# A change to a kernel

A Trainium2 kernel in raw Bass. Each change is traced through the code before it is run; then its result is given, and at the end why.

## The inputs

The reference program's inputs, by name, type and shape:

~~~text
x: float32 [16, 128, 128]
ctx_1024: float32 [16, 128, 128]
fside_BxS2_0: float32 [16, 128]
itok_BxS2_0_7: int32 [16, 128]
mask_BxS2_bf0: bool [16, 128]
L0_attn_w_qkv: float32 [128, 384]
L0_attn_w_out: float32 [128, 128]
L0_xattn_Wq: float32 [128, 128]
L0_xattn_Wk_b: float32 [8, 128, 128]
L0_xattn_Wv_b: float32 [8, 128, 128]
L0_xattn_Wo: float32 [128, 128]
L0_xattn_bo: float32 [128]
L0_ffn_in_proj_w: float32 [384, 128]
L0_ffn_in_proj_b: float32 [384]
L0_ffn_out_proj_w: float32 [128, 128]
L0_ffn_out_proj_b: float32 [128]
L0_ffn_ln1_g: float32 [128]
L0_ffn_ln1_b: float32 [128]
L0_ffn_ln2_g: float32 [128]
L0_ffn_ln2_b: float32 [128]
L0_ffn_wg: float32 [128, 8]
L0_ffn_w1: float32 [8, 128, 512]
L0_ffn_b1: float32 [8, 512]
L0_ffn_w2: float32 [8, 512, 128]
L0_ffn_b2: float32 [8, 128]
~~~

## The kernel

This version passes the check below. Parts that the changes do not touch are left out, as marked.

~~~python
import numpy as np
import concourse.bass as bass
from concourse import mybir
from contextlib import ExitStack
B, S, D = 16, 128, 128
H, HD = 16, 8
NBUCKET = 8
MH, MHD = 4, 32
E, FF = 8, 512
CAP = B * S // E
EPS = 1e-5
MASKED = float(2 ** 100)
QUADS = 4
T = 2 * B
PERIODS = range(-3, T + 6)
# ... lines 16 to 32 stand in the diff
    nloads = [0]
    NPOS = S // B
    st = ExitStack()
    with st:
        def sb(name, shape, dt=f32):
            return st.enter_context(nc.sbuf_tensor(name, shape, dt))
# ... lines 39 to 42 left out
        wq_sb = sb("wq_sb", [128, D])
        wkv_sb = sb("wkv_sb", [128, NBUCKET, 2 * D])
# ... lines 45 to 50 left out
        wg_sb = sb("wg_sb", [128, E])
# ... lines 52 to 55 left out
        ident = sb("ident", [128, 128])
        causal = sb("causal", [128, 2, QUADS, 128], bf16)
        ident_bf = sb("ident_bf", [128, 128], bf16)
        samepos = sb("samepos", [128, 128], bf16)
        before = sb("before", [128, 128], bf16)
        ones_bf = sb("ones_bf", [128, 128], bf16)
        rank = sb("rank", [128, B, E])
# ... lines 63 to 72 stand in the diff
        padT_words = sb("padT_words", [128, B // 4], mybir.dt.int32)
        negpadT = sb("negpadT", [128, B])
        y1T = sb("y1T", [128, B, S])
# ... lines 76 to 82 stand in the diff
        veps = sb("veps", [128, 1])
        minus_half = sb("minus_half", [128, 1])
# ... lines 85 to 92 stand in the diff
        negsel = sb("negsel", [128, QUADS, S], f32r)
        p_sb = sb("p_sb", [128, 2, QUADS, QUADS, S])
        m_sb = sb("m_sb", [128, 2, QUADS, QUADS])
        pT = sb("pT", [128, 2, QUADS, QUADS, S])
        oT = sb("oT", [128, 2, 2 * S])
        rden = sb("rden", [128, H])
        o_sb = sb("o_sb", [128, 2, D])
        ofT = sb("ofT", [128, S])
        loop_room = p_sb[:, :, :, :, :].rearrange("p u j r k -> p (u j r k)")
# ... lines 102 to 119 stand in the diff
        ve16 = sb("ve16", [128, B])
        half16 = sb("half16", [128, B])
        rs16 = sb("rs16", [128, B])
        spare = wkv_sb[:, :, :].rearrange("p e n -> p (e n)")
# ... lines 124 to 133 left out
        kept = over_wkv(B * E, E)
        keptT = over_wkv(128)
        crep = over_wkv(D)
        b1w2 = over_wkv(E * D, D)
# ... lines 138 to 156 stand in the diff
            f_sum f_drec f_divided f_pT_done f_pT_copied f_pv_done aT_ready f_proj_done z_ready w_ready y1_ready
            y1T_done y1T_copied logits_done route_step shifted gexp_ready pick_ready gate_ready place_done
            kept_ready keptT_done keptT_copied cblk_ready xb_ready hot_done gated ffn_done out_rows""".split()
        assert len(names) == len(set(names))
        s = {n: sem(n) for n in names}
        sT_done = [s["sT_0"], s["sT_1"], s["sT_2"], s["sT_3"]]
        block = st.enter_context(nc.Block())
        def bcast(v):
            return v.unsqueeze(2).broadcast_to([128, B, E])
        def group(g):
            return slice(32 * g, 32 * g + 32)
        def v_slots(t):
# ... lines 169 to 188 stand in the diff
            sp.dma_start(padT_words[:, :], padT).then_inc(s["times_in"], 16)
            sp.dma_start(wq_sb[:, :], wq).then_inc(s["xw_in"], 16)
            sp.dma_start(w_out_sb[:, 1, :], wo).then_inc(s["xw_in"], 16)
            sp.dma_start(bo_rows[:, :], bo.partition_broadcast(128)).then_inc(s["xw_in"], 16)
            loads = [(w1t_sb[:, :, :, :], w1t.rearrange("e (c p) d -> p e c d", p=128)),
                     (w2_sb[:, :, :, :], w2.rearrange("e (c p) d -> p e c d", p=128)),
# ... lines 195 to 209 stand in the diff
                  .then_inc(s["stored"], 16)
# ... lines 211 to 216 stand in the diff
            dve.memset(m_pad[:, :], 0.0).then_inc(s["ones_ready"], 1)
            dve.memset(vaug, 0.0).then_inc(s["ones_ready"], 1)
# ... lines 219 to 222 left out
            dve.wait_ge(s["consts_in"], 48)
# ... lines 224 to 245 left out
            def norm_rows(t):
# ... lines 247 to 249 left out
                dve.tensor_scalar(xn[:, :], x_sb[:, t % B, :], mv[:, 0:1], rstd[:, :],
                                  ALU.subtract, ALU.mult).then_inc(s["xn_ready"], 1)
            def spread(dst, rows):
                return dve.tensor_tensor(dst, rows.unsqueeze(1).broadcast_to([128, QUADS, S]),
                                         heads[:, 0, :].unsqueeze(2).broadcast_to([128, QUADS, S]), ALU.mult)
# ... lines 255 to 264 stand in the diff
                spread(kTm[:, t % 2, :, :], keysT(t)).then_inc(s["kTm_ready"], 1)
            def queries_by_head(t):
                dve.wait_ge(s["qk_copied"], t + 1)
                if t >= 2:
                    for g in range(QUADS):
                        dve.wait_ge(sT_done[g], t - 1)
                spread(qTm[:, t % 2, :, :], qk_sb[:, t % 2, 0, :]).then_inc(s["qTm_ready"], 1)
# ... lines 272 to 281 left out
            def divide(t):
# ... lines 283 to 288 left out
                dve.tensor_tensor(o_sb[:, t % 2, :].rearrange("p (h d) -> p h d", d=HD), o16[:, :, 0:HD],
                                  rden[:, :].unsqueeze(2).broadcast_to([128, H, HD]),
                                  ALU.mult).then_inc(s["o_ready"], 1)
            def residual(t):
                if t >= B:
                    dve.wait_ge(s["bo_added"], t - B + 1)
# ... lines 295 to 308 stand in the diff
                                  ALU.mult, ALU.add).then_inc(s["negpad_ready"], 1)
                dve.tensor_scalar(negpadT[:, :], padT_words[:, :].bitcast(mybir.dt.uint8), MASKED, -MASKED,
                                  ALU.mult, ALU.add).then_inc(s["negpad_ready"], 1)
                dve.wait_ge(s["negpad_ready"], 2)
            def cross_masks(b):
                dve.scalar_tensor_tensor(xmask[:, b, :], tk[:, b, :], tq[:, b:b + 1], negpad[:, b, :],
                                         ALU.is_le, ALU.mult).then_inc(s["xmask_ready"], 1)
                dve.tensor_scalar(xmaskT[:, b, :], tk[:, b, :], tq[:, b:b + 1], negpadT[:, b:b + 1],
                                  ALU.is_ge, ALU.mult).then_inc(s["xmaskT_ready"], 1)
# ... lines 318 to 330 left out
            for p in PERIODS:
# ... lines 332 to 359 left out
                if p == B - 4:
# ... lines 361 to 371 stand in the diff
                    cross_masks(p - 3)
                if live(p + 1):
                    maxima(p + 1)
            for i in range(4):
                dve.wait_ge(s["qk_done"], 2 * i + 2)
                if i % 2 == 0:
                    dve.wait_ge(s["kblk_zeroed"], i // 2 + 1)
                for j in range(MH - 1):
                    rows = slice(MHD * j, MHD * (j + 1))
# ... lines 381 to 474 left out
        def _(pool):
            pool.wait_ge(s["ones_ready"], 8)
            def norm_power(t):
                pool.wait_ge(s["veps_ready"], t + 1)
                if t >= 1:
# ... lines 480 to 498 stand in the diff
                    pool.wait_ge(s["xw_in"], 48)
                pool.wait_ge(s["xn_ready"], t + 1)
                rows = x_sb[:, t % B, :]
                pool.tensor_tensor(rows, rows, bo_rows[:, :], ALU.add).then_inc(s["bo_added"], 1)
# ... lines 503 to 506 left out
            for p in PERIODS:
                if live(p + 3):
# ... lines 509 to 527 stand in the diff
            pool.wait_ge(s["y0_ready"], B)
            pool.tensor_tensor(x_sb[:, :, :], x_sb[:, :, :], ln_rows[:, 3, :].unsqueeze(1).broadcast_to([128, B, D]),
                               ALU.add).then_inc(s["xb_ready"], 1)
            pool.wait_ge(s["f_xT_done"], B)
            pool.tensor_tensor(y0, y0, ob_rows[:, :].unsqueeze(1).broadcast_to([128, B, D]), ALU.add)\
# ... lines 533 to 552 left out
        def _(act):
# ... lines 554 to 569 left out
            def exp_group(t, g):
# ... lines 571 to 573 left out
                act.activation(pT[:, t % 2, g, :, :], quad[4 + g], ACT.Exp).then_inc(s["exped"], 1)
            def copy_heads(t):
# ... lines 576 to 578 left out
                act.copy(oT[:, t % 2, :], bank[4][:, 0:2 * S]).then_inc(s["oT_copied"], 1)
            def copy_qk(t):
                act.wait_ge(s["qkv_done"], t + 1)
# ... lines 582 to 592 stand in the diff
                if t >= 3:
# ... lines 594 to 608 stand in the diff
            for p in PERIODS:
                if live(p):
                    turn_max(p)
                if live(p + 2):
# ... lines 613 to 618 stand in the diff
                if live(p - 1):
                    copy_heads(p - 1)
                if live(p + 2):
# ... lines 622 to 629 stand in the diff
                    y0T_copy(p - Y0_TURN)
            act.wait_ge(s["ffn_w_in"], 16 * nloads[0])
            act.wait_ge(s["w_ffq_ready"], 2)
            for i in range(4):
# ... lines 634 to 636 left out
                rows = slice(MHD * (MH - 1), MHD * MH)
# ... lines 638 to 644 left out
            for m in range(B + 4):
                if m < B:
                    act.wait_ge(s["f_least_ready"], m + 1)
                    for r in range(QUADS):
                        ins = act.activation(p_sb[:, (m // 4) % 2, m % 4, r, :], quad[m % 4][:, r, :], ACT.Exp,
# ... lines 650 to 665 left out
            for b in range(B):
                act.wait_ge(s["y1T_done"], b + 1)
                act.copy(y1T[:, b, :], bank[4 + b % 2][:, 0:128]).then_inc(s["y1T_copied"], 1)
                if b in (1, 9):
                    half = b // 9
# ... lines 671 to 682 left out
        def _(pe):
# ... lines 684 to 696 left out
            def turn_o(t):
# ... lines 698 to 700 left out
                for i in range(2):
                    mm = pe.transpose(bank[3][:, S * i:S * (i + 1)], oT[:, t % 2, S * i:S * (i + 1)], ident[:, :])
# ... lines 703 to 714 left out
            def scores_by_key(t):
                pe.wait_ge(s["qTm_ready"], t + 1)
                if t >= 1:
                    pe.wait_ge(s["exped"], 4 * t)
                if t >= 2:
# ... lines 720 to 728 stand in the diff
                    pe.wait_ge(s["f_xT_copied"], t - Y0_TURN)
                if t >= B:
                    pe.wait_ge(s["xmaskT_ready"], t - B + 1)
# ... lines 732 to 741 left out
            def less_max(t):
                pe.wait_ge(s["mT_copied"], t + 1)
                for j in range(QUADS):
                    for g in range(QUADS):
                        mm = pe.matmul(quad[4 + g][:, j, :], negsel[group(g), j, :], mT[group(g), :],
# ... lines 747 to 749 left out
            def scores_by_query(t):
                pe.wait_ge(s["kTm_ready"], t + 1)
                if t == 0:
                    pe.wait_ge(s["consts_in"], 48)
                if t >= B:
                    pe.wait_ge(s["xmask_ready"], t - B + 1)
                for g in (0, 1, 3, 2):
                    if g == 0 and t >= 1:
# ... lines 758 to 763 stand in the diff
                        pe.wait_ge(s["resid_done"], t - 3)
                    if t >= B:
                        pe.matmul(quad[g], ident_bf[:, :],
                                  xmask[:, t - B, :].unsqueeze(1).broadcast_to([128, QUADS, S]),
# ... lines 768 to 774 left out
            def weighted_sum(t):
# ... lines 776 to 780 left out
                for i in range(2):
                    for w in range(2):
                        for c in range(QUADS):
                            h = 8 * i + 2 * c + w
                            mm = pe.matmul(quad[4][32 * c:32 * c + 32, i, :], vaug[:, t % 3, h, :],
                                           pT[:, t % 2, h // 4, h % 4, :], start=(w == 0), stop=(w == 1),
                                           skip_group_check=True)
                mm.then_inc(s["pv_done"], 1)
            def project_qkv(t):
                pe.wait_ge(s["xnT_copied"], t + 1)
                if t >= 2:
                    pe.wait_ge(s["exped"], 4 * (t - 2) + 2)
                elif t == 1:
                    pe.wait_ge(s["qk_copied"], 1)
# ... lines 795 to 797 left out
                if t < B:
                    for a in range(2):
# ... lines 800 to 806 stand in the diff
                if t == 0:
                    pe.wait_ge(s["attn_w_in"], 16)
                if t == B:
# ... lines 810 to 827 stand in the diff
                else:
                    pe.wait_ge(s["m_copied"], i)
                pe.wait_ge(s["exped"], min(4 * p + 4, 4 * T))
                for e in range(2 * i, 2 * i + 2):
                    for c in range(FC):
                        mm = pe.matmul(quad[7][:, e % 2, :], w1t_sb[:, e, c, :], w2_sb[:, e, c, :],
                                       start=(c == 0), stop=(c == FC - 1))
                mm.then_inc(s["m_done"], 1)
            def y0T_turn(b, p):
                pe.wait_ge(s["y0_ready"], b + 1)
                pe.wait_ge(s["exped"], min(4 * p + 3, 4 * T))
                if b >= 1:
                    pe.wait_ge(s["f_xT_copied"], b)
                pe.transpose(bank[6][:, 0:128], y0[:, b, :], ident[:, :]).then_inc(s["f_xT_done"], 1)
            for p in PERIODS:
                if live(p):
# ... lines 844 to 849 stand in the diff
                    turn_heads(p - 3)
# ... lines 851 to 858 left out
                if live(p - 1):
# ... lines 860 to 867 stand in the diff
                    y0T_turn(p - Y0_TURN, p)
# ... lines 869 to 871 left out
            pe.wait_ge(s["oT_copied"], T)
            pe.wait_ge(s["resid_done"], T)
            pe.wait_ge(s["o_ready"], T)
            pe.wait_ge(s["mT_copied"], T)
            pe.wait_ge(s["exped"], 4 * T)
            for i in range(4):
# ... lines 878 to 884 left out
                for g in range(4 * i, 4 * i + 4):
                    mm = pe.matmul(quad[4 + i][:, g % 4, :], y0T[:, g, :], inw_sb[:, 2 * D:3 * D],
# ... lines 887 to 892 left out
            for m in range(B + 4):
                if m < B:
# ... lines 895 to 898 left out
                    pe.matmul(quad[m % 4], qT[:, m, :], kblk(slice(0, 128), m, 1)[:, 0], start=False, stop=True,
                              skip_group_check=True).then_inc(s["f_s_done"], 1)
                n = m - 3
                if 0 <= n < B:
# ... lines 903 to 905 left out
                    for r in range(QUADS):
                        mm = pe.transpose(quad[4 + n % 2][:, r, :], p_sb[:, (n // 4) % 2, n % 4, r, :], ident[:, :])
                    mm.then_inc(s["f_pT_done"], 1)
                n = m - 4
                if n >= 0:
# ... lines 911 to 914 left out
                    for j in range(MH):
                        mm = pe.matmul(quad[6 + i % 2][MHD * j:MHD * (j + 1), n % 4, :],
# ... lines 917 to 954 left out
            for k in range(1, B):
                mm = pe.matmul(bank[7][:, k * E:B * E], ones_bf[:, :], picks[:, 0:(B - k) * E],
# ... lines 957 to 963 left out
            for m in range(B + 1):
                if m < B:
                    if m >= 2:
                        pe.wait_ge(s["gated"], m - 1)
                    for e in range(E):
                        row = m * E + e
                        mm = pe.matmul(quad[2 * (m % 2) + e // 4][:, e % 4, :],
# ... lines 971 to 983 left out
def kernel(**inputs):
# ... lines 985 to 988 left out
    a = {k: _np.asarray(v) for k, v in inputs.items()}
    import ml_dtypes
    bf = ml_dtypes.bfloat16
# ... lines 992 to 1001 stand in the diff
        "w_out": a["L0_attn_w_out"],
        "wq": a["L0_xattn_Wq"],
        "wkv": _np.concatenate([a["L0_xattn_Wk_b"], a["L0_xattn_Wv_b"]], axis=2),
        "wo": a["L0_xattn_Wo"],
# ... lines 1006 to 1023 left out
        "c_causal": _np.stack([_np.stack([_np.where(flip * (32 * c + p[:, None] % 32 - p) >= 0, 0.0, -MASKED)
                                          for c in range(4)], axis=1) for flip in (1, -1)], axis=1).astype(bf),
        "c_samepos": _np.where(p[:, None] % 8 == p[None, :] % 8, 0.0, MASKED).astype(bf),
        "c_before": (p[:, None] < p[None, :]).astype(bf),
# ... lines 1028 to 1033 stand in the diff
    arrays = {k: _np.ascontiguousarray(v) for k, v in arrays.items()}
    nc = _bacc.Bacc("TRN2", target_bir_lowering=False, num_devices=1)
# ... lines 1036 to 1041 stand in the diff
~~~

## The check

Each version is built for the chip and then run in the instruction-level simulator with its race detector on. The run must end, and the outputs must be finite and agree with the reference within bounds. A version can fail by a data race, a semaphore race, a deadlock, NaN or inf, wrong values, a read of memory that it has not written, or a refusal by the build. The simulator fills memory that was never written with NaN and refuses most reads of bytes that still belong to an earlier tile.

## Change 1, to the kernel above

~~~diff
--- before.py
+++ after.py
@@ -16,17 +16,18 @@
 Y0_STATS, Y0_ROWS, Y0_TURN = 20, 21, 22
 def live(t):
     return 0 <= t < T
-def kv_halves(p):
-    if p < 3:
-        return []
-    double = range(4, 15, 2)
-    first = p - 3 + sum(d < p for d in double)
-    return [n for n in range(first, first + 1 + (p in double)) if n < 2 * B]
-KV_PERIOD = {n: p for p in PERIODS for n in kv_halves(p)}
-def decoder_kernel(nc, x, ctxT, fside, fsideT, itok, pad, padT, w_qkv, w_out, wq, wkv, wo, bo,
+SORT_TILES = 23
+SORT_GROUP = 3
+SORT_GROUPS = 8
+SORT_FROM = 5
+def sort_group(p):
+    return p - SORT_FROM if 0 <= p - SORT_FROM < SORT_GROUPS else None
+def tiles_of(i):
+    return range(SORT_GROUP * i, min(SORT_GROUP * (i + 1), SORT_TILES))
+def decoder_kernel(nc, x, ctx, fside, fsideT, itokT, pad, padT, w_qkv, w_out, wq, wkv, wo, bo,
                    inw, inb, ow, ob, g1, be1, g2, be2, wg, w1t, b1t, w2, b2,
                    c_ident, c_ident_bf, c_heads, c_causal, c_samepos, c_before, c_rank,
-                   c_batchof, c_pick_expert, out):
+                   c_batchof, c_pick_expert, c_sort, ctx_sorted, kv_sorted, out):
     f32, f32r, bf16 = mybir.dt.float32, mybir.dt.float32r, mybir.dt.bfloat16
     ALU, ACT, AX = mybir.AluOpType, mybir.ActivationFunctionType, mybir.AxisListType
     FC = FF // 128
@@ -63,10 +64,13 @@
         batchof = sb("batchof", [128, B])
         heads = sb("heads", [128, 2, QUADS])
         x_sb = sb("x_sb", [128, B, D])
-        ctx_sb = sb("ctx_sb", [128, B, S])
-        itok_i = sb("itok_i", [128, B, S], mybir.dt.int32)
-        itok_bf = sb("itok_bf", [128, B, S], bf16)
-        onehot = sb("onehot", [128, B, NBUCKET, S], bf16)
+        ctx_sb = sb("ctx_sb", [128, B, D])
+        y0 = sb("y0", [128, B, D])[:, :, :]
+        room = sb("room", [128, 4 * B * S])
+        itokT_i = sb("itokT_i", [128, B], mybir.dt.int32)
+        sort_c = sb("sort_c", [128, 112])
+        slot_i = sb("slot_i", [128, B], mybir.dt.int32)
+        tile_bucket = sb("tile_bucket", [128, 24], mybir.dt.int32)
         tk = sb("tk", [128, B, S])
         tq = sb("tq", [128, B])
         pad_words = sb("pad_words", [128, B, S // 4], mybir.dt.int32)
@@ -76,7 +80,7 @@
         both_masks = y1T[:, :, :].rearrange("p b s -> p (b s)").bitcast(bf16)\
             .rearrange("p (a b s) -> p a b s", a=2, b=B)
         xmask, xmaskT = both_masks[:, 0], both_masks[:, 1]
-        negpad = itok_i[:, :, :].rearrange("p b s -> p (b s)").bitcast(bf16)[:, 0:B * S]\
+        negpad = y0[:, :, :].rearrange("p b s -> p (b s)").bitcast(bf16)[:, 0:B * S]\
             .rearrange("p (b s) -> p b s", b=B)
         stats = sb("stats", [128, 6])
         mv = sb("mv", [128, 2])
@@ -85,8 +89,8 @@
         rstd = sb("rstd", [128, 1])
         xn = sb("xn", [128, D])
         xnT = sb("xnT", [128, S])
-        cm = sb("cm", [128, 2, NBUCKET, S])
-        kv_sb = sb("kv_sb", [128, 2, B, D])
+        kv_sb = sb("kv_sb", [128, B, 2 * D])
+        mexp = sb("mexp", [128, E, D])
         qk_sb = sb("qk_sb", [128, 2, 2, S])
         m_pad = sb("m_pad", [128, 128])
         mT = sb("mT", [128, S], f32r)
@@ -102,18 +106,33 @@
         kTm, qTm = (loop_room[:, 1024 * i:1024 * (i + 1)].rearrange("p (u j k) -> p u j k", u=2, j=QUADS)
                     for i in range(2))
         vaug = loop_room[:, 2048:3584].rearrange("p (u h c) -> p u h c", u=3, h=H)
-        free = onehot[:, :, :, :].rearrange("p b e s -> p (b e s)").bitcast(f32)
-        spans = [free[:, i * B * S:(i + 1) * B * S].rearrange("p (b s) -> p b s", b=B) for i in range(4)]
+        spans = [room[:, i * B * S:(i + 1) * B * S].rearrange("p (b s) -> p b s", b=B) for i in range(4)]
         y0T, qT, z16, aT = spans
-        y0 = itok_i[:, :, :].bitcast(f32)
+        srt = room[:, 0:3072].rearrange("p (t d) -> p t d", d=D)
+        kv_stage = room[:, 3072:4608].rearrange("p (u t n) -> p u t n", u=2, t=SORT_GROUP)
+        srtT = room[:, 4608:4992].rearrange("p (t k) -> p t k", k=S)
+        zeros = room[:, 4992:5120]
+        counted = room[:, 5120:5256]
+        hotT = room[:, 5256:5320].bitcast(bf16).rearrange("p (b e) -> p b e", e=NBUCKET)
+        bucket_sums = room[:, 5320:5324].bitcast(bf16)
+        itok_f = room[:, 5324:5340]
+        over = room[:, 5340:5468].rearrange("p (e i) -> p e i", e=NBUCKET)
+        ntiles, first, beyond = (room[:, 5468 + 8 * i:5476 + 8 * i] for i in range(3))
+        earlier = room[:, 5492:5556].rearrange("p (e f) -> p e f", e=NBUCKET)
+        spot = room[:, 5556:5684].rearrange("p (b e) -> p b e", e=NBUCKET)
+        slot_f = room[:, 5684:5700]
+        passed = room[:, 5700:5892].rearrange("p (t e) -> p t e", e=NBUCKET)
+        bucket_f = room[:, 5892:5916]
+        bucket_no = sort_c[:, 0:8]
+        steps_of_128 = sort_c[:, 8:24]
+        before_e = sort_c[:, 24:88].rearrange("p (e f) -> p e f", e=NBUCKET)
+        tile_no = sort_c[:, 88:112]
         y1 = tk[:, :, :]
         vM = ctx_sb[:, :, :]
         prod = pT[:, :, :, :, :].rearrange("p u j r q -> p u (j r q)")[:, :, 0:E * D]\
             .rearrange("p u (e d) -> p u e d", e=E)
-        mexp = cm[:, 0, :, :]
         cblk = p_sb[:, 0, :, :, :].rearrange("p j r k -> p (j r) k")
-        pick_expert = itok_bf[0:E, :, :].rearrange("p b s -> p (b s)").bitcast(f32)\
-            .rearrange("p (e r) -> p e r", e=E)
+        pick_expert = sb("pick_expert", [E, E, 128])
         pick_all = sb("pick_all", [E, 128])
         st16 = sb("st16", [128, B, 6])
         mv16 = sb("mv16", [128, B, 2])
@@ -138,19 +157,19 @@
         keptT_bf = sb("keptT_bf", [128, 128], bf16)
         pick_bf = sb("pick_bf", [128, B, E], bf16)
         def kblk(rows, g, n):
-            half = (kv_sb[rows, :, :, :].rearrange("p a b c -> p (a b c)"),
+            half = (kv_sb[rows, :, :].rearrange("p b n -> p (b n)"),
                     w1t_sb[rows, :, :, :].rearrange("p a b c -> p (a b c)"))[g // 8]\
                 .rearrange("p (g j s) -> p g j s", g=B // 2, j=MH)
             return half[:, g % 8:g % 8 + n]
         ps = st.enter_context(nc.psum_tensor("ps", [128, 8, 512], f32))
         bank = [ps[:, i, :] for i in range(8)]
         quad = [b.rearrange("p (r k) -> p r k", r=QUADS) for b in bank]
-        names = """ident_in consts_in itok_in wkv_in times_in x_in x_rest_in wqkv_in attn_w_in ctx_in xw_in
+        names = """ident_in consts_in sort_in zeros_ready zero_rows sort_step counting counts_done counts_copied slots_ready
+            buckets_ready scattered sorted_in wkv_in srtT_done srtT_copied kvs_done kvs_copied kvs_stored kv_in times_in x_in x_rest_in wqkv_in attn_w_in ctx_in xw_in
             ffn_w_in ones_ready wq_ready w_ffq_ready bn_step veps_ready pow_done xn_ready xT_done xnT_copied
             qkv_done qk_copied v_copied v_placed kTm_ready qTm_ready s_low s_high max_low max_high mT_done
             mT_copied sT_0 sT_1 sT_2 sT_3 exped pv_done oT_copied oTT_done den_done o_ready fT_done
-            fT_copied proj_done resid_done bo_added itok_ready onehot_step negpad_ready xmask_ready
-            xmaskT_ready cm_ready kv_done kv_copied
+            fT_copied proj_done resid_done bo_added negpad_ready xmask_ready xmaskT_ready
             stored m_done m_copied cb_done b1w2_ready crep_done
             crep_copied st_step mv_step ve_ready rs_ready y0_ready y0_biased f_xT_done f_xT_copied
             qk_done qT_ready kblk_zeroed k_ready k_last_ready v_done v_ready f_s_done f_least_ready f_exped
@@ -169,20 +188,24 @@
             pairs = vaug[:, t % 3, :, :].rearrange("p h c -> p (h c)").rearrange("p (m c) -> p m c", c=64)
             return bass.AP(pairs.tensor, pairs.offset, [list(pairs.ap[0]), [64, H // 2], [48, 2], [1, HD]])
         def keysT(t):
-            return kv_sb[:, 0, t - B, :] if t >= B else qk_sb[:, t % 2, 1, :]
+            return qk_sb[:, t % 2, 1, :]
         @block.sync
         def _(sp):
             sp.dma_start(x_sb[:, 0:4, :], x[0:4].rearrange("b s d -> s b d")).then_inc(s["x_in"], 16)
             sp.dma_start(w_qkv_sb[:, :], w_qkv).then_inc(s["wqkv_in"], 16)
             sp.dma_start(ident[:, :], c_ident).then_inc(s["ident_in"], 16)
             sp.dma_start(heads[:, :, :], c_heads).then_inc(s["consts_in"], 16)
+            sp.dma_start(itokT_i[:, :], itokT).then_inc(s["sort_in"], 16)
+            sp.dma_start(sort_c[:, :], c_sort).then_inc(s["sort_in"], 16)
+            sp.dma_start(before[:, :], c_before).then_inc(s["sort_in"], 16)
             sp.dma_start(causal[:, :, :, :], c_causal).then_inc(s["consts_in"], 16)
             sp.dma_start(ident_bf[:, :], c_ident_bf).then_inc(s["consts_in"], 16)
             sp.dma_start(x_sb[:, 4:B, :], x[4:B].rearrange("b s d -> s b d")).then_inc(s["x_rest_in"], 16)
             sp.dma_start(w_out_sb[:, 0, :], w_out).then_inc(s["attn_w_in"], 16)
-            sp.dma_start(itok_i[:, :, :], itok.partition_broadcast(128)).then_inc(s["itok_in"], 16)
-            sp.dma_start(ctx_sb[:, :, :], ctxT.rearrange("b d s -> d b s")).then_inc(s["ctx_in"], 16)
-            sp.dma_start(wkv_sb[:, :, :], wkv.rearrange("e d n -> d e n")).then_inc(s["wkv_in"], 16)
+            sp.dma_start(ctx_sb[:, :, :], ctx.rearrange("b s d -> s b d")).then_inc(s["ctx_in"], 16)
+            sp.wait_ge(s["zeros_ready"], 1)
+            sp.dma_start(ctx_sorted.rearrange("(t p) d -> p t d", p=128),
+                         zeros.unsqueeze(1).broadcast_to([128, 24, D])).then_inc(s["zero_rows"], 16)
             sp.dma_start(tk[:, :, :], fside.partition_broadcast(128)).then_inc(s["times_in"], 16)
             sp.dma_start(tq[:, :], fsideT).then_inc(s["times_in"], 16)
             sp.dma_start(pad_words[:, :, :], pad.partition_broadcast(128)).then_inc(s["times_in"], 16)
@@ -195,15 +218,34 @@
                      (b1t_sb[:, :, :], b1t.rearrange("(c p) e -> p c e", p=128)), (b2_sb[:, :], b2),
                      (inw_sb[:, :], inw), (inb_col[:, :], inb), (ow_sb[:, :], ow),
                      (ob_rows[:, :], ob.partition_broadcast(128)),
-                     (wg_sb[:, :], wg), (samepos[:, :], c_samepos), (before[:, :], c_before),
+                     (wg_sb[:, :], wg), (samepos[:, :], c_samepos),
                      (rank[:, :, :], c_rank), (batchof[:, :], c_batchof),
                      (pick_all[:, :], c_pick_expert[:, E, :])]
             loads += [(ln_rows[:, i, :], v.partition_broadcast(128)) for i, v in enumerate((g1, be1, g2, be2))]
             for dst, src in loads:
                 sp.dma_start(dst, src).then_inc(s["ffn_w_in"], 16)
-            sp.wait_ge(s["onehot_step"], 4 * NBUCKET)
-            sp.dma_start(pick_expert, c_pick_expert[:, 0:E, :]).then_inc(s["ffn_w_in"], 16)
+            sp.dma_start(pick_expert[:, :, :], c_pick_expert[:, 0:E, :]).then_inc(s["ffn_w_in"], 16)
             nloads[0] = len(loads) + 1
+            def bucket_weights(i):
+                for t in tiles_of(i):
+                    e = sp.value_load(tile_bucket[0:1, t:t + 1], min_val=0, max_val=NBUCKET - 1)
+                    sp.dma_start(wkv_sb[:, t % 8, :], wkv[bass.ds(e, 1), :, :].rearrange("o d n -> d (o n)"))\
+                      .then_inc(s["wkv_in"], 16)
+            sp.wait_ge(s["buckets_ready"], 1)
+            bucket_weights(0)
+            bucket_weights(1)
+            sp.wait_ge(s["scattered"], 16 * B)
+            for i in range(SORT_GROUPS):
+                n = len(tiles_of(i))
+                rows = ctx_sorted[384 * i:384 * i + 128 * n].rearrange("(t p) d -> p t d", p=128)
+                sp.dma_start(srt[:, SORT_GROUP * i:SORT_GROUP * i + n, :], rows).then_inc(s["sorted_in"], 16)
+            for i in range(SORT_GROUPS):
+                n = len(tiles_of(i))
+                sp.wait_ge(s["kvs_copied"], 2 * i + n - 1)
+                rows = kv_sorted[384 * i:384 * i + 128 * n].rearrange("(t p) n -> p t n", p=128)
+                sp.dma_start(rows, kv_stage[:, i % 2, 0:n, :]).then_inc(s["kvs_stored"], 16)
+                if i + 2 < SORT_GROUPS:
+                    bucket_weights(i + 2)
             for i in range(B // 2):
                 sp.wait_ge(s["out_rows"], 2 * i + 2)
                 sp.dma_start(out[2 * i:2 * i + 2].rearrange("b s d -> s b d"), y0[:, 2 * i:2 * i + 2, :])\
@@ -211,6 +253,7 @@
             sp.wait_ge(s["stored"], 16 * (B // 2))
         @block.vector
         def _(dve):
+            dve.memset(zeros, 0.0).then_inc(s["zeros_ready"], 1)
             dve.memset(minus_half[:, :], -0.5).then_inc(s["ones_ready"], 1)
             dve.memset(half16[:, :], -0.5).then_inc(s["ones_ready"], 1)
             dve.memset(ones_bf[:, :], 1.0).then_inc(s["ones_ready"], 1)
@@ -255,10 +298,7 @@
             def keys_by_head(t):
                 if t == 0:
                     dve.wait_ge(s["consts_in"], 48)
-                if t < B:
-                    dve.wait_ge(s["qk_copied"], t + 1)
-                else:
-                    dve.wait_ge(s["kv_copied"], 2 * (t - B) + 1)
+                dve.wait_ge(s["qk_copied"], t + 1)
                 if t >= 2:
                     dve.wait_ge(s["s_low"], 2 * t - 2)
                     dve.wait_ge(s["s_high"], 2 * t - 2)
@@ -295,14 +335,43 @@
                 dve.wait_ge(s["proj_done"], t + 1)
                 rows = x_sb[:, t % B, :]
                 dve.tensor_tensor(rows, rows, bank[2][:, 128:256], ALU.add).then_inc(s["resid_done"], 1)
-            def one_hots(i, e0, e1):
-                if i == 0 and e0 == 0:
-                    dve.wait_ge(s["itok_in"], 16)
-                    dve.tensor_copy(itok_bf[:, :, :], itok_i[:, :, :]).then_inc(s["itok_ready"], 1)
-                    dve.wait_ge(s["itok_ready"], 1)
-                for e in range(e0, e1):
-                    dve.tensor_scalar(onehot[:, 4 * i:4 * i + 4, e, :], itok_bf[:, 4 * i:4 * i + 4, :],
-                                      float(e), None, ALU.is_equal).then_inc(s["onehot_step"], 1)
+            def bucket_hots():
+                dve.wait_ge(s["sort_in"], 48)
+                dve.tensor_copy(itok_f, itokT_i[:, :]).then_inc(s["sort_step"], 1)
+                dve.wait_ge(s["sort_step"], 1)
+                dve.tensor_tensor(hotT, itok_f.unsqueeze(2).broadcast_to([128, B, NBUCKET]),
+                                  bucket_no.unsqueeze(1).broadcast_to([128, B, NBUCKET]), ALU.is_equal)\
+                   .then_inc(s["counting"], 1)
+                dve.wait_ge(s["counting"], 1)
+                dve.tensor_reduce(over[:, :, 0], hotT.rearrange("p b e -> p e b"), AX.X, ALU.add)\
+                   .then_inc(s["sort_step"], 1)
+                dve.wait_ge(s["sort_step"], 2)
+                dve.tensor_copy(bucket_sums, over[:, :, 0]).then_inc(s["counting"], 1)
+            def bucket_slots():
+                done = [2]
+                def settle(ins):
+                    done[0] += 1
+                    ins.then_inc(s["sort_step"], 1)
+                    dve.wait_ge(s["sort_step"], done[0])
+                dve.wait_ge(s["counts_copied"], 1)
+                settle(dve.tensor_tensor(over, counted[:, 128:136].unsqueeze(2).broadcast_to([128, NBUCKET, 16]),
+                                         steps_of_128.unsqueeze(1).broadcast_to([128, NBUCKET, 16]), ALU.is_gt))
+                settle(dve.tensor_reduce(ntiles, over, AX.X, ALU.add))
+                settle(dve.tensor_tensor(earlier, ntiles.unsqueeze(1).broadcast_to([128, NBUCKET, NBUCKET]),
+                                         before_e, ALU.mult))
+                settle(dve.tensor_reduce(first, earlier, AX.X, ALU.add))
+                settle(dve.tensor_tensor(beyond, first, ntiles, ALU.add))
+                settle(dve.tensor_scalar(first, first, 128.0, None, ALU.mult))
+                settle(dve.tensor_tensor(spot, counted[:, 0:128].rearrange("p (b e) -> p b e", e=NBUCKET),
+                                         first.unsqueeze(1).broadcast_to([128, B, NBUCKET]), ALU.add))
+                settle(dve.tensor_tensor(spot, spot, hotT, ALU.mult))
+                settle(dve.tensor_reduce(slot_f, spot, AX.X, ALU.add))
+                dve.tensor_copy(slot_i[:, :], slot_f).then_inc(s["slots_ready"], 1)
+                settle(dve.tensor_tensor(passed, beyond.unsqueeze(1).broadcast_to([128, 24, NBUCKET]),
+                                         tile_no.unsqueeze(2).broadcast_to([128, 24, NBUCKET]), ALU.is_le))
+                settle(dve.tensor_reduce(bucket_f, passed, AX.X, ALU.add))
+                dve.tensor_scalar(tile_bucket[:, :], bucket_f, float(NBUCKET - 1), None, ALU.min)\
+                   .then_inc(s["buckets_ready"], 1)
             def pad_masks():
                 dve.wait_ge(s["times_in"], 64)
                 dve.tensor_scalar(negpad, pad_words[:, :, :].bitcast(mybir.dt.uint8), MASKED, -MASKED,
@@ -361,11 +430,10 @@
                     dve.wait_ge(s["xw_in"], 48)
                     dve.tensor_scalar(wq_sb[:, :], wq_sb[:, :], HD ** -0.5, None, ALU.mult)\
                        .then_inc(s["wq_ready"], 1)
-                if p in (1, 2):
-                    one_hots(0, 4 * p - 4, 4 * p)
-                if p in (4, 5, 10, 11, 16, 17):
-                    half = p % 6 - 4
-                    one_hots(p // 6 + 1, 4 * half, 4 * half + 4)
+                if p == -2:
+                    bucket_hots()
+                if p == 0:
+                    bucket_slots()
                 if p == 3:
                     pad_masks()
                 if 0 <= p - 3 < B:
@@ -480,19 +548,22 @@
                     pool.wait_ge(s["xn_ready"], t)
                 pool.tensor_tensor(rstd[:, :], veps[:, :], minus_half[:, :], ALU.pow)\
                     .then_inc(s["pow_done"], 1)
-            def bucket_ctx(b):
-                pool.wait_ge(s["onehot_step"], NBUCKET * (b // 4 + 1))
+            def scatter_ctx(b):
                 if b == 0:
                     pool.wait_ge(s["ctx_in"], 16)
-                if b >= 2:
-                    pool.wait_ge(s["kv_done"], 2 * b - 2)
-                pool.tensor_tensor(cm[:, b % 2, :, :], onehot[:, b, :, :],
-                                   ctx_sb[:, b, :].unsqueeze(1).broadcast_to([128, NBUCKET, S]),
-                                   ALU.mult).then_inc(s["cm_ready"], 1)
+                    pool.wait_ge(s["zero_rows"], 16)
+                    pool.wait_ge(s["slots_ready"], 1)
+                pool.indirect_dma_start(ctx_sorted[:, :], bass.IndirectOffsetOnAxis(slot_i[:, b:b + 1], 0),
+                                        ctx_sb[:, b, :], None).then_inc(s["scattered"], 16)
+            def gather_kv(b):
+                if b == 0:
+                    pool.wait_ge(s["kvs_stored"], 16 * SORT_GROUPS)
+                pool.indirect_dma_start(kv_sb[:, b, :], None, kv_sorted[:, :],
+                                        bass.IndirectOffsetOnAxis(slot_i[:, b:b + 1], 0)).then_inc(s["kv_in"], 16)
             def v_place(t):
-                pool.wait_ge(s["kv_copied"], 2 * (t - B) + 2)
+                pool.wait_ge(s["kv_in"], 16 * (t - B + 1))
                 pool.wait_ge(s["pv_done"], t - 2)
-                pool.tensor_copy(v_slots(t), kv_sb[:, 1, t - B, :].rearrange("p (m w d) -> p m w d", w=2, d=HD))\
+                pool.tensor_copy(v_slots(t), kv_sb[:, t - B, D:2 * D].rearrange("p (m w d) -> p m w d", w=2, d=HD))\
                     .then_inc(s["v_placed"], 1)
             def add_bo(t):
                 if t == B:
@@ -509,19 +580,20 @@
                     norm_power(p + 3)
                 if 0 <= p - Y0_STATS < B:
                     y0_power(p - Y0_STATS)
-                for b in range(B):
-                    if p == KV_PERIOD[2 * b] - 1:
-                        bucket_ctx(b)
+                if 1 <= p < 4:
+                    for b in range(5 * p - 5, 5 * p if p < 3 else B):
+                        scatter_ctx(b)
+                if SORT_FROM + SORT_GROUPS <= p < SORT_FROM + SORT_GROUPS + 8:
+                    for b in range(2):
+                        gather_kv(2 * (p - SORT_FROM - SORT_GROUPS) + b)
                 if B <= p + 1 < T:
                     v_place(p + 1)
                 if B <= p + 3 < T:
                     add_bo(p + 3)
                 if p == T:
-                    pool.wait_ge(s["kTm_ready"], T)
                     pool.wait_ge(s["v_placed"], B)
-                    for g in range(QUADS):
-                        pool.wait_ge(sT_done[g], T)
-                    pool.memset(kv_sb[:, :, :, :], 0.0).then_inc(s["kblk_zeroed"], 1)
+                    pool.wait_ge(s["qkv_done"], T)
+                    pool.memset(kv_sb[:, :, :], 0.0).then_inc(s["kblk_zeroed"], 1)
             pool.wait_ge(s["m_done"], 4)
             pool.memset(w1t_sb[:, :, :, :], 0.0).then_inc(s["kblk_zeroed"], 1)
             pool.wait_ge(s["ffn_w_in"], 16 * nloads[0])
@@ -582,11 +654,8 @@
                 if t >= 2:
                     act.wait_ge(s["qTm_ready"], t - 1)
                     act.wait_ge(s["kTm_ready"], t - 1)
-                if t < B:
-                    act.copy(qk_sb[:, t % 2, :, :], bank[5][:, 0:2 * S].rearrange("p (a k) -> p a k", a=2))\
-                       .then_inc(s["qk_copied"], 1)
-                else:
-                    act.copy(qk_sb[:, t % 2, 0, :], bank[5][:, 0:S]).then_inc(s["qk_copied"], 1)
+                act.copy(qk_sb[:, t % 2, :, :], bank[5][:, 0:2 * S].rearrange("p (a k) -> p a k", a=2))\
+                   .then_inc(s["qk_copied"], 1)
             def place_v(t):
                 if t == 0:
                     act.wait_ge(s["ones_ready"], 8)
@@ -594,15 +663,29 @@
                     act.wait_ge(s["pv_done"], t - 2)
                 act.copy(v_slots(t), bank[5][:, 2 * S:3 * S].rearrange("p (m w d) -> p m w d", w=2, d=HD))\
                    .then_inc(s["v_copied"], 1)
-            def kv_copy(n, slot):
-                act.wait_ge(s["kv_done"], n + 1)
-                act.copy(kv_sb[:, n % 2, n // 2, :], bank[7 - slot][:, 0:S]).then_inc(s["kv_copied"], 1)
+            def copy_counts():
+                act.wait_ge(s["counts_done"], 1)
+                act.copy(counted, bank[7][:, 0:136]).then_inc(s["counts_copied"], 1)
+            def copy_sorted(i):
+                n = len(tiles_of(i))
+                act.wait_ge(s["srtT_done"], i + 1)
+                if i >= 1:
+                    act.wait_ge(s["kvs_done"], 2 * i)
+                act.copy(srtT[:, 0:n, :], quad[1][:, 1:1 + n, :]).then_inc(s["srtT_copied"], 1)
+            def kvs_copy(i):
+                if i >= 2:
+                    act.wait_ge(s["kvs_stored"], 16 * (i - 1))
+                act.wait_ge(s["kvs_done"], 2 * i + 1)
+                act.copy(kv_stage[:, i % 2, 0:2, :], bank[6].rearrange("p (t n) -> p t n", t=2))\
+                   .then_inc(s["kvs_copied"], 1)
+                act.wait_ge(s["kvs_done"], 2 * i + 2)
+                n = len(tiles_of(i))
+                if n > 2:
+                    act.copy(kv_stage[:, i % 2, 2, :], bank[7][:, 0:2 * D]).then_inc(s["kvs_copied"], 1)
             def expert_copy(i):
                 act.wait_ge(s["m_done"], i + 1)
                 act.copy(mexp[:, 2 * i:2 * i + 2, :], quad[7][:, 0:2, :]).then_inc(s["m_copied"], 1)
             def y0T_copy(b):
-                if b == 0:
-                    act.wait_ge(s["cm_ready"], B // 4)
                 act.wait_ge(s["f_xT_done"], b + 1)
                 act.copy(y0T.rearrange("p g (b j) -> p g b j", j=NPOS)[:, :, b, :],
                          bank[6][:, 0:128].rearrange("p (g j) -> p g j", j=NPOS)).then_inc(s["f_xT_copied"], 1)
@@ -613,6 +696,10 @@
                     turn_xn(p + 2)
                 if live(p - 3):
                     turn_heads(p - 3)
+                if p == -1:
+                    copy_counts()
+                if sort_group(p) is not None:
+                    copy_sorted(sort_group(p))
                 if live(p):
                     for g in range(QUADS):
                         exp_group(p, g)
@@ -622,8 +709,8 @@
                     copy_qk(p + 2)
                     if p + 2 < B:
                         place_v(p + 2)
-                for slot, n in enumerate(kv_halves(p)):
-                    kv_copy(n, slot)
+                if sort_group(p) is not None:
+                    kvs_copy(sort_group(p))
                 if T - 3 <= p < T + 1:
                     expert_copy(p - (T - 3))
                 if 0 <= p - Y0_TURN < B:
@@ -720,9 +807,10 @@
                     pe.wait_ge(s["oT_copied"], t - 1)
                 pe.wait_ge(s["qk_copied"], min(t + 2, T))
                 pe.wait_ge(s["v_copied"], min(t + 2, B))
-                kv_now = sum(len(kv_halves(p)) for p in range(t))
-                if kv_now:
-                    pe.wait_ge(s["kv_copied"], kv_now)
+                if t == 0:
+                    pe.wait_ge(s["counts_copied"], 1)
+                if sort_group(t - 1) is not None:
+                    pe.wait_ge(s["kvs_copied"], 2 * sort_group(t - 1) + len(tiles_of(sort_group(t - 1))) - 1)
                 if t > T - 3:
                     pe.wait_ge(s["m_copied"], t - (T - 3))
                 if t > Y0_TURN:
@@ -758,6 +846,8 @@
                         pe.wait_ge(s["mT_copied"], t)
                     if g == 1:
                         pe.wait_ge(s["xnT_copied"], min(t + 2, T))
+                        if sort_group(t - 1) is not None:
+                            pe.wait_ge(s["srtT_copied"], sort_group(t - 1) + 1)
                     if g == 3 and t >= 3:
                         pe.wait_ge(s["o_ready"], t - 2)
                     if g == 2 and t >= 4:
@@ -800,7 +890,9 @@
                         pe.matmul(quad[5][:, a, :], w_qkv_sb[:, a * D:(a + 1) * D], xnT[:, :], start=True, stop=True)
                     mm = pe.matmul(quad[5][:, 2, :], xnT[:, :], w_qkv_sb[:, 2 * D:3 * D], start=True, stop=True)
                 else:
-                    mm = pe.matmul(quad[5][:, 0, :], wq_sb[:, :], xnT[:, :], start=True, stop=True)
+                    pe.matmul(quad[5][:, 0, :], wq_sb[:, :], xnT[:, :], start=True, stop=True)
+                    pe.wait_ge(s["kv_in"], 16 * (t - B + 1))
+                    mm = pe.transpose(quad[5][:, 1, :], kv_sb[:, t - B, 0:D], ident[:, :])
                 mm.then_inc(s["qkv_done"], 1)
             def project_out(t):
                 pe.wait_ge(s["fT_copied"], t + 1)
@@ -810,18 +902,33 @@
                     pe.wait_ge(s["xw_in"], 48)
                 pe.matmul(bank[2][:, 128:256], ofT[:, :], w_out_sb[:, t // B, :], start=True, stop=True)\
                   .then_inc(s["proj_done"], 1)
-            def bucket_kv(n, slot, p):
-                b = n // 2
-                if n == 0:
-                    pe.wait_ge(s["wkv_in"], 16)
-                pe.wait_ge(s["cm_ready"], b + 1)
-                pe.wait_ge(s["exped"], 4 * p + 4)
-                for e in range(NBUCKET):
-                    w = wkv_sb[:, e, (n % 2) * D:(n % 2 + 1) * D]
-                    ctx = cm[:, b % 2, e, :]
-                    lhsT, rhs = (ctx, w) if n % 2 else (w, ctx)
-                    mm = pe.matmul(bank[7 - slot][:, 0:S], lhsT, rhs, start=(e == 0), stop=(e == NBUCKET - 1))
-                mm.then_inc(s["kv_done"], 1)
+            def count_buckets():
+                pe.wait_ge(s["counting"], 2)
+                hots = hotT.rearrange("p b e -> p (b e)")
+                pe.matmul(bank[7][:, 0:128], before[:, :], hots, start=True, stop=False, skip_group_check=True)
+                for k in range(1, B):
+                    pe.matmul(bank[7][:, k * NBUCKET:128], ones_bf[:, :], hots[:, 0:128 - k * NBUCKET],
+                              start=False, stop=(k == B - 1), skip_group_check=True)
+                pe.matmul(bank[7][:, 128:136], ones_bf[:, :], bucket_sums, start=True, stop=True,
+                          skip_group_check=True).then_inc(s["counts_done"], 1)
+            def turn_sorted(i):
+                pe.wait_ge(s["sorted_in"], 16 * (i + 1))
+                for a, t in enumerate(tiles_of(i)):
+                    mm = pe.transpose(quad[1][:, 1 + a, :], srt[:, t, :], ident[:, :])
+                mm.then_inc(s["srtT_done"], 1)
+            def sorted_kv(i, p):
+                pe.wait_ge(s["srtT_copied"], i + 1)
+                tiles = tiles_of(i)
+                pe.wait_ge(s["wkv_in"], 16 * (tiles[-1] + 1))
+                for a, t in enumerate(tiles):
+                    if a != 1:
+                        pe.wait_ge(s["exped"], 4 * p + 3 + a // 2)
+                    where = bank[6 + a // 2][:, (a % 2) * 2 * D:(a % 2 + 1) * 2 * D]
+                    mm = pe.matmul(where, srtT[:, a, :], wkv_sb[:, t % 8, :], start=True, stop=True)
+                    if a == 1:
+                        mm.then_inc(s["kvs_done"], 2 if len(tiles) == 2 else 1)
+                    if a == 2:
+                        mm.then_inc(s["kvs_done"], 1)
             def experts(i, p):
                 if i == 0:
                     pe.wait_ge(s["ffn_w_in"], 16 * nloads[0])
@@ -844,6 +951,8 @@
                     turn_max(p)
                 if live(p + 2):
                     turn_xn(p + 2)
+                if sort_group(p) is not None:
+                    turn_sorted(sort_group(p))
                 if live(p - 2):
                     turn_o(p - 2)
                 if live(p - 3):
@@ -860,8 +969,10 @@
                     weighted_sum(p - 1)
                 if live(p + 2):
                     project_qkv(p + 2)
-                for slot, n in enumerate(kv_halves(p)):
-                    bucket_kv(n, slot, p)
+                if p == -2:
+                    count_buckets()
+                if sort_group(p) is not None:
+                    sorted_kv(sort_group(p), p)
                 if T - 3 <= p < T + 1:
                     experts(p - (T - 3), p)
                 if 0 <= p - Y0_TURN < B:
@@ -992,10 +1103,10 @@
     p = _np.arange(128)
     arrays = {
         "x": a["x"],
-        "ctxT": a["ctx_1024"].transpose(0, 2, 1),
+        "ctx": a["ctx_1024"],
         "fside": a["fside_BxS2_0"],
         "fsideT": a["fside_BxS2_0"].T,
-        "itok": a["itok_BxS2_0_7"],
+        "itokT": a["itok_BxS2_0_7"].T,
         "pad": a["mask_BxS2_bf0"].view(_np.int32),
         "padT": _np.ascontiguousarray(a["mask_BxS2_bf0"].T).view(_np.int32),
         "w_qkv": a["L0_attn_w_qkv"],
@@ -1028,6 +1139,9 @@
         "c_rank": _np.broadcast_to(_np.arange(E, 0, -1, dtype=_np.float32), (128, B, E)),
         "c_batchof": (p[:, None] // E == _np.arange(B)[None, :]).astype(_np.float32),
     }
+    row = _np.concatenate([_np.arange(8), 128 * _np.arange(16),
+                           (_np.arange(8)[:, None] > _np.arange(8)).reshape(64), _np.arange(24)])
+    arrays["c_sort"] = _np.broadcast_to(row, (128, 112)).astype(_np.float32)
     rows = _np.eye(E)[:, None, None, :] * _np.eye(E)[:, :, None, None]
     rows = _np.concatenate([rows, rows.sum(axis=1, keepdims=True)], axis=1)
     arrays["c_pick_expert"] = _np.broadcast_to(rows, (E, E + 1, B, E)).reshape(E, E + 1, 128).astype(_np.float32)
@@ -1036,6 +1150,8 @@
     args = {k: nc.dram_tensor(k, v.shape, _mybir.dt.from_np(v.dtype), kind="ExternalInput").ap()
             for k, v in arrays.items()}
     out = nc.dram_tensor("out", (B, S, D), _mybir.dt.float32, kind="ExternalOutput").ap()
-    decoder_kernel(nc, **args, out=out)
+    ctx_sorted = nc.dram_tensor("ctx_sorted", (24 * S, D), _mybir.dt.float32, kind="Internal").ap()
+    kv_sorted = nc.dram_tensor("kv_sorted", (24 * S, 2 * D), _mybir.dt.float32, kind="Internal").ap()
+    decoder_kernel(nc, **args, ctx_sorted=ctx_sorted, kv_sorted=kv_sorted, out=out)
     r = _run(nc, [arrays], core_ids=[0])
     return r.results[0]["out"]
~~~

### Trace

1. Hunks in order.
- Constants: `kv_halves` goes; `SORT_TILES=23`, 8 groups of 3 tiles in periods 5..12.
- SBUF: `itok_i`, `itok_bf`, `onehot`, `cm` go; `y0`, `room`, `itokT_i`, `sort_c`, `slot_i`, `tile_bucket`, `mexp`, `pick_expert` come; `kv_sb` is reshaped and `negpad` moves onto `y0`.
- `room` views: `srt`, `kv_stage`, `srtT`, `zeros` and the tables.
- Semaphores: `sort_in`, `sorted_in`, `wkv_in`, `kvs_*`, `kv_in`, `scattered` and others.
- SP: zero fill, bucket weights through `value_load`, 8 sorted loads, 8 stores.
- DVE: `bucket_hots`, `bucket_slots`. Pool: scatter, gather, `v_place`, memset waits.
- ACT: `copy_counts` (bank 7), `copy_sorted` (bank 1), `kvs_copy` (banks 6, 7).
- PE: `count_buckets`, `turn_sorted`, `sorted_kv`, the key transpose in bank 5.
- Host: new inputs and two Internal DRAM tensors.

2. Space per partition. Removed: 8 + 4 + 32 + 8 = 52 KiB. Added: `y0` 8, `room` 32, `mexp` 4, `pick_expert` 4 KiB, under 1 KiB of small tensors. The total falls. `room` has 8192 words and its last table ends at 5916.

3. Is the counting right? `before` gives the tokens at earlier partitions of batch b. The 15 matmuls with `k` = 1..15 add the column sums of batches b-k. The last one, `bank[7][:, 128:136]` with start=True, clears the bank's bits but not its data, and the first group is finished by then. `bucket_sums` holds at most 16, exact in bf16. `over` compares the total with 0, 128, ..., 1920, giving ceil(total/128). The tile total is at most 16 + 7 = 23, which matches `SORT_TILES`. `first` is the prefix sum times 128, and `passed` counts the buckets whose `beyond <= tile_no`, capped at 7. Slots are distinct and below 2944. The arithmetic holds.

4. Order of the table steps. Each `settle` waits for its own increment: `sort_step` starts at 2 and rises by one. `tensor_copy(slot_i)` increments `slots_ready` and later steps do not write its input. The final `tile_bucket` op follows the settled `bucket_f`. PE waits `counting` 2, ACT waits `counts_done`, DVE waits `counts_copied`. The first user of bank 7 in the score loop waits `counts_copied` at t == 0. That chain is closed.

5. Scatter. Pool waits `ctx_in`, `zero_rows` 16 and `slots_ready` before b = 0. Periods 1, 2, 3 issue b = 0..4, 5..9, 10..15. SP waits `scattered` for 256, the full sum. The 16 scatters are mutually unordered, but their rows are distinct; whether the detector takes an indirect write as the whole tensor is not shown.

6. Weight slots. Tiles 0..5 go to slots 0..5 at once. After group 0 is copied, `bucket_weights(2)` loads tiles 6, 7, 8 into slots 6, 7, 0; tile 0's matmul is finished, since `kvs_copied` reached 2. After group 1 (`kvs_copied` 4), tiles 9, 10, 11 take slots 1, 2, 3, whose users 1, 2, 3 are done. Reuse of bytes is safe.

7. Could a wait here be met by the wrong increments? The sorted loads:
`for i in range(SORT_GROUPS): ... .then_inc(s["sorted_in"], 16)`
All 8 are issued back to back, with no wait between them. PE at p = 5 does `pe.wait_ge(s["sorted_in"], 16 * (i + 1))`, so 16 while up to 128 are coming. The Trainium skill's DMA page says a DMA's 16 units come one at a time from engines that finish independently, and that `sem >= 16·(k+1)` may pass before DMA k has landed when another in flight shares the semaphore. With 12 engines done for load 0 and 4 done for load 1, the value is 16 and part of `srt[:, 0:3, :]` is still old. No other wait stands between this and `pe.transpose(quad[1][:, 1 + a, :], srt[:, t, :], ...)`. For i = 3 the wait is 64 out of 128, the same case; only i = 7 waits for the full 128. Same queue does not help, as that page denies completion order per issuing engine. This one stays open.

8. The same shape elsewhere. `wkv_in`: group 0 waits 48 while 6 loads (96) are issued together. `kvs_stored`: `kvs_copy(2)` waits 16 while stores 0 and 1 may both be in flight. `kv_in`: gathers go two per period, and PE waits 16 for t = 16. By contrast `consts_in` 48, `sort_in` 48, `times_in` 64 and `xw_in` 48 are full sums, so they name no subset.

9. kv banks. `sorted_kv` at p waits `exped` 4p+3 for bank 6 and 4p+4 for bank 7. Group 0 adds 2 to `kvs_done`; group 7 (tiles 21, 22) adds 2 at once, reaching 16. `kvs_copied` ends at 15, and SP's wait 2·7+2-1 = 15 agrees. The next `scores_by_key` waits for the same count before it overwrites.

10. Bank 1. `turn_sorted(i)` writes `quad[1][:, 1:4]` just after `turn_xn(p + 2)`. The printed wait of `scores_by_query` on `xnT_copied` at g == 1 suggests that the turned rows also lie in bank 1, read by ACT. `turn_sorted` waits only for `sorted_in`, so PE could write the bank while ACT reads its columns 0:128. The Trainium skill calls a PE write beside an ACT read in one bank and quadrant a collision, disjoint columns included. The body of `turn_xn` is left out, so its bank is inferred. A second possible fault.

11. Deadlock. Gathers start at p = 13 and wait for 8 stores, the last fed by p = 12. PE needs `kv_in` 16 in `project_qkv(16)` at p = 14, after it. SP's store i needs only group i copied, and group i+2's weights follow. No cycle appears.

12. Late aliases. `memset(kv_sb)` waits `v_placed` B and `qkv_done` T, the two readers of gathered rows. `negpad` on `y0` is last read at p = 18, before the y0 rows at 21. `y0T` over `srt` is written from p = 22, after all PE transposes. The last tile of `kv_sorted` is unwritten, but no slot points there.

13. Weighing. The arithmetic, space and slot reuse hold. The first doubtful point met is the partial wait on `sorted_in` (16 of 128 in flight) at p = 5, repeated for `wkv_in`, `kvs_stored` and `kv_in`; it exists whatever the timing. The bank 1 overlap comes just after it and depends on an unseen line. A simulator that treats same-queue increments as ordered would let the first through. The forecast is a semaphore race, met first at `sorted_in`.

Verdict before the run: it fails with a semaphore race (chance of passing: 30 in 100).

### Result

The version failed with a semaphore race.

~~~text
SemaphoreRace: PE (I-4411) waits for semaphore $112 sorted_in >= 16, which can be met by SP (I-177) (incremented it to 16) and also by SP (I-184) (incremented it to 128): on hardware the wait may pass after either.
~~~

## Trying a fix

Step 7 found it: PE's I-4411 at `sorted_in >= 16` is the first `turn_sorted`, I-177 and I-184 SP's first and last sorted loads (16, 128). Each next load, and step 8's `wkv_in`, `kvs_stored` and `kv_in` transfers, must wait for the earlier total; this needs no added semaphores.

~~~diff
--- before.py
+++ after.py
@@ -228,4 +228,6 @@
             nloads[0] = len(loads) + 1
             def bucket_weights(i):
+                if i >= 1:
+                    sp.wait_ge(s["wkv_in"], 16 * SORT_GROUP * i)
                 for t in tiles_of(i):
                     e = sp.value_load(tile_bucket[0:1, t:t + 1], min_val=0, max_val=NBUCKET - 1)
@@ -240,7 +242,10 @@
                 rows = ctx_sorted[384 * i:384 * i + 128 * n].rearrange("(t p) d -> p t d", p=128)
                 sp.dma_start(srt[:, SORT_GROUP * i:SORT_GROUP * i + n, :], rows).then_inc(s["sorted_in"], 16)
+                sp.wait_ge(s["sorted_in"], 16 * (i + 1))
             for i in range(SORT_GROUPS):
                 n = len(tiles_of(i))
                 sp.wait_ge(s["kvs_copied"], 2 * i + n - 1)
+                if i >= 1:
+                    sp.wait_ge(s["kvs_stored"], 16 * i)
                 rows = kv_sorted[384 * i:384 * i + 128 * n].rearrange("(t p) n -> p t n", p=128)
                 sp.dma_start(rows, kv_stage[:, i % 2, 0:n, :]).then_inc(s["kvs_stored"], 16)
@@ -559,4 +564,6 @@
                 if b == 0:
                     pool.wait_ge(s["kvs_stored"], 16 * SORT_GROUPS)
+                else:
+                    pool.wait_ge(s["kv_in"], 16 * b)
                 pool.indirect_dma_start(kv_sb[:, b, :], None, kv_sorted[:, :],
                                         bass.IndirectOffsetOnAxis(slot_i[:, b:b + 1], 0)).then_inc(s["kv_in"], 16)
~~~

Every uncounted increment now follows the increments counted by PE, ACT or Pool. The added waits concern transfers already issued, at full totals: 16 per sorted load, 48 per full weight group, 16 per store and gather. They close no cycle and take no space. The likely bank 1 overlap of step 10, or a conservative view of indirect rows, may still show as a second fault; these keep the chance moderate. Chance of passing: 66 in 100.

The patched version failed with a data race.

~~~text
PsumBankConflict: PSUM bank conflict (core 0): Activation READ(ps) and the earlier PE WRITE(ps) both use PSUM bank 1, partitions 0-31, and nothing orders them: the earlier instruction is PE instruction #429 and engine Activation is only synchronized with PE instructions through #426. Two engines may not access one 2048-byte PSUM bank within the same 32-partition quadrant at the same time, reads included and whether or not their bytes overlap (here partitions 0-127 on PE and 0-127 on Activation): the bank is one single-ported RAM per partition and the hardware does not arbitrate. On trn2 the NEFF runs to completion and NRT reports TRAINIUM_NC_ERROR_TYPE_PSUM_COLLISION (NRT_EXEC_COMPLETED_WITH_ERR, code 1004), a colliding read can return corrupted data and a colliding Activation or DVE write is mostly dropped; measured for every pairing of a PE write, an Activation read or write and a DVE read or write in one block, clean across quadrants and across banks. Order the two with a semaphore wait, or put them on different banks. (neuron-cc's scheduler fences such pairs, in a pass concourse 
~~~

### A second try, on top of the first

The run shows the semaphore race gone; a second fault that it hid now shows, step 10's bank 1 overlap. The earlier writer is PE #429, unordered with an Activation read of bank 1; Activation is synchronized with PE only through #426. The message is cut in its closing remark. In a period, PE issues `turn_xn(p + 2)`, likely ending at #426, then `turn_sorted(i)`, three transposes into `quad[1][:, 1:4]`, likely #427 to #429, after waiting only for `sorted_in`. Activation may still be copying the turned rows, likely from bank 1. The added transposes set it off. PE must first see that copy done: period p = `i + SORT_FROM` needs `xnT_copied` at p + 3, the count that `scores_by_query(p + 1)` takes for this bank. `copy_sorted` is already covered by `srtT_done` and `srtT_copied`.

~~~diff
--- before.py
+++ after.py
@@ -921,4 +921,5 @@
             def turn_sorted(i):
                 pe.wait_ge(s["sorted_in"], 16 * (i + 1))
+                pe.wait_ge(s["xnT_copied"], i + SORT_FROM + 3)
                 for a, t in enumerate(tiles_of(i)):
                     mm = pe.transpose(quad[1][:, 1 + a, :], srt[:, t, :], ident[:, :])
~~~

For i = 0 the wait is 8, the count after the copy of t = 7, so PE enters bank 1 only after Activation has left it. Activation issues that copy before `turn_heads` and `copy_sorted`, and its input is already transposed, so no cycle is likely. Banks 5, 6 and 7 have printed waits that fit. Left are the gathers, the late aliases in `room` and left-out lines, none yet shown to be at fault. Chance of passing: 77 in 100.

The patched version passed the check.

The passing run, not repeated on a chip, confirms both orderings; which Activation copy met PE in bank 1 stays a guess at the left-out `turn_xn`. The patch cures both faults. "Each next load" and its siblings "must wait" is too strong: a semaphore per in-flight slot would also do. Given up is the overlap of the sorted loads, the gathers, successive stores and weight groups, and of `turn_sorted` with the copy. No run tested the `wkv_in`, `kvs_stored` or `kv_in` hunk alone.

## Why change 1 failed

An increment outside a wait's count is safe when it is ordered after that wait, or after the increments that the wait counted; here it was ordered after neither. The Trainium skill's DMA page gives the ground: engines finish independently, and DMAs in flight that share a semaphore can fill a partial wait. Before the change one DMA each brought `ctx_sb` and `wkv_sb`, on a semaphore of its own, and `kv_sb` was written by Activation copies, counted in order.

The second rule is the one on PSUM: two engines may not use one bank and 32-partition quadrant at once, disjoint columns included. Before the change PE had no `turn_sorted` to issue between `turn_xn` and the wait on `xnT_copied` in `scores_by_query`.

A chip would be at risk: the DMA page reports stale partitions in this pattern on trn2. That this kernel returns wrong data there is not run.

The trace in hindsight. The forecast was right. Step 7 decided it. Step 8's siblings, `wkv_in`, `kvs_stored` and `kv_in`, were not reported, as the run stopped at the first; the patched version orders all three. Step 10 rested on the left-out body of `turn_xn`, yet the second run reported an unordered PE write and Activation read in bank 1, as it suspected, and the version passed once `turn_sorted` waited for `xnT_copied`. Step 13 had the order of the two faults right. Step 1's "8 groups of 3 tiles" is wrong for the last group, which has the 2 tiles that step 9 names; nothing in the forecast rested on it. Step 5's doubt about unordered scatters is eased only for the simulator: the patched version keeps those scatters.

To carry over. When a change issues several DMAs on one semaphore without waiting between them, compare each wait with the total that can be in flight: a wait below that total names no particular DMA, even on one queue. Then check each PSUM bank that the change newly reads or writes for another engine that may read or write it at the same time in the same 32-partition quadrant, whatever the columns.
